# A change to a kernel

A Trainium2 kernel in raw Bass. Each change is traced through the code before it is run; then its result is given, and at the end why.

## The inputs

The reference program's inputs, by name, type and shape:

~~~text
L0_attn_x: float32 [32, 256, 128]
L0_attn_ln_w: float32 [128]
L0_attn_ln_b: float32 [128]
L0_attn_wq: float32 [16, 128, 8]
L0_attn_wk: float32 [16, 128, 8]
L0_attn_wv: float32 [16, 128, 8]
L0_attn_wo: float32 [128, 128]
L0_ffn_W: float32 [128, 128]
L0_ffn_b: float32 [128]
L0_ffn_lora_down: float32 [4, 100]
L0_ffn_lora_up: float32 [50, 4]
L0_ffn_down_aux: float32 [100, 128]
L0_ffn_up_aux: float32 [128, 50]
~~~

## The kernel

This version passes the check below. Parts that the changes do not touch are left out, as marked.

~~~python
from contextlib import ExitStack
import concourse.bass as bass
from concourse import mybir
F32 = mybir.dt.float32
BF16 = mybir.dt.bfloat16
ALU = mybir.AluOpType
ACT = mybir.ActivationFunctionType
P = 128
BATCHES, SEQ, D = 32, 256, 128
HEADS = 16
HD = D // HEADS
NB = SEQ // P
PARTS = 3
PART_ROWS = PARTS * HD
SPLIT_ROWS = PARTS * PART_ROWS
MAX_PARTS = 2
SCORE_ROWS = SPLIT_ROWS + MAX_PARTS
GROUP = 4
GROUPS = HEADS // GROUP
HALF = HEADS // 2
VW = P // GROUP
PW = SEQ + P
EPS = 1e-5
SCALE = float(HD) ** -0.5
LOWEST = -3.0e38
RING = 3
FIRST, LAST = -4, BATCHES + 2
LOOP_FROM = 4
LOOP_TO = LOOP_FROM + (BATCHES - 5 - LOOP_FROM) // RING * RING
RANK, DDIM, UDIM = 4, 100, 50
class Iteration:
    def __init__(self, eng, base, u, cache):
        self.eng, self.base, self.u, self.cache = eng, base, u, cache
        self.static = isinstance(base, int)
    def runs(self, offset):
        return not self.static or 0 <= self.base + self.u + offset < BATCHES
    def batch(self, offset):
        return self.base + (self.u + offset)
    def ring(self, offset):
        return ((self.base if self.static else LOOP_FROM) + self.u + offset) % RING
    def done(self, offset, per=1):
        c = self.u + offset + 1
        if self.static:
            return per * min(max(0, self.base + c), BATCHES)
        if (c, per) not in self.cache:
            self.cache[c, per] = self.eng.snap((self.base + c) * per if per > 1 else self.base + c)
        return self.cache[c, per]
def iterate(eng, step):
    for it in range(FIRST, LOOP_FROM):
        step(Iteration(eng, it, 0, {}))
    with eng.Fori(LOOP_FROM, LOOP_TO - RING + 1, RING) as base:
        cache = {}
        for u in range(RING):
            step(Iteration(eng, base, u, cache))
    for it in range(LOOP_TO, LAST + 1):
        step(Iteration(eng, it, 0, {}))
def build(nc, x, ln_w, ln_b, wq, wk, wv, wo, w_t, bias, down_t, up_t, down_aux, up_aux_t, out):
    with ExitStack() as ctx:
        def sb(name, shape, dt=F32):
            return ctx.enter_context(nc.sbuf_tensor(name, shape, dt))
        def sem(name):
            return ctx.enter_context(nc.semaphore(name))
        def sems(name, n):
            return [sem(f"{name}{i}") for i in range(n)]
        max_bank = [ctx.enter_context(nc.psum_tensor(f"max_bank{i}", [P, 512], F32)) for i in range(2)]
        score_bank = [ctx.enter_context(nc.psum_tensor(f"score_bank{i}", [P, 512], F32)) for i in range(2)]
        pv_bank = [ctx.enter_context(nc.psum_tensor(f"pv_bank{i}", [P, 512], F32)) for i in range(2)]
        bank6 = ctx.enter_context(nc.psum_tensor("bank6", [P, 512], F32))
        bank7 = ctx.enter_context(nc.psum_tensor("bank7", [P, 512], F32))
        ident = sb("ident", [P, P])
        ident_b = sb("ident_b", [P, P], BF16)
        causal = sb("causal", [P, SEQ])
        ones_row = sb("ones_row", [1, P])
        wq_s, wk_s, wv_s, wo_s = (sb(n, [P, D]) for n in ("wq_s", "wk_s", "wv_s", "wo_s"))
# ... lines 75 to 79 left out
        down_s, up_s = sb("down_s", [DDIM, RANK]), sb("up_s", [RANK, UDIM])
        daux_s, uaux_s = sb("daux_s", [DDIM, D]), sb("uaux_s", [UDIM, D])
        low1, low2 = sb("low1", [RANK, D]), sb("low2", [UDIM, D])
        zero_rows = sb("zero_rows", [MAX_PARTS * HEADS, SEQ], BF16)
        xa = sb("xa", [P, NB, D])
        power = sb("power", [P, NB])
        st1, mv1, ve1, rs1 = sb("st1", [P, NB, 6]), sb("mv1", [P, NB, 2]), sb("ve1", [P, NB]), sb("rs1", [P, NB])
        xhat = sb("xhat", [P, NB, D])
        yT = sb("yT", [P, SEQ])
        parts = sb("parts", [P, PARTS, 2, SEQ], BF16)
        rest = sb("rest", [P, 2, SEQ])
        v_ext = [sb(f"v_ext{i}", [P, NB, HEADS, VW]) for i in range(RING)]
        qx = [sb(f"qx{i}", [P, HEADS, SEQ], BF16) for i in range(RING)]
        kx = [sb(f"kx{i}", [P, HEADS, SEQ], BF16) for i in range(RING)]
        rowmax = [sb(f"rowmax{i}", [P, NB, HALF]) for i in range(2)]
        mpart = [sb(f"mpart{i}", [P, NB, MAX_PARTS, HALF], BF16) for i in range(2)]
        mT = [sb(f"mT{i}", [MAX_PARTS * HALF, SEQ], BF16) for i in range(2)]
        probs = sb("probs", [P, HEADS, 2 * SEQ])
        pv_s = [sb(f"pv_s{i}", [P, SEQ]) for i in range(2)]
        rden = [sb(f"rden{i}", [P, NB, GROUP]) for i in range(2)]
# ... lines 100 to 108 left out
        f = sb("f", [P, NB, D])
        st3, mv3, ve3, rs3 = sb("st3", [P, NB, 6]), sb("mv3", [P, NB, 2]), sb("ve3", [P, NB]), sb("rs3", [P, NB])
        y = sb("y", [P, NB, D])
        q_rows = nc.dram_tensor("q_rows", [(PART_ROWS + MAX_PARTS) * HEADS, SEQ], BF16).ap()
        k_rows = nc.dram_tensor("k_rows", [(2 * PARTS - 1) * P, SEQ], BF16).ap()
        s_w = sem("weights_loaded")
        s_const = sem("constants_made")
        s_zero = sem("zero_rows_made_and_stored")
        s_const2 = sem("buffers_filled")
        s_low = sem("low_rank_product")
        s_lowc = sem("low_rank_copied")
        s_xa, s_xr, s_st = sem("xa_loaded"), sem("xr_loaded"), sem("y_stored")
        s_nm3 = sem("shift3")
        s_ve1, s_ve2, s_ve3 = (sem(f"variance_plus_eps{i}") for i in (1, 2, 3))
        s_stat1, s_mv1, s_rs1, s_xhat = sem("stats1"), sem("mean_var1"), sem("rstd1"), sem("xhat_ready")
        s_xT, s_yT = sem("xT_in_bank6"), sem("yT_ready")
        s_qk, s_p1, s_rest, s_p2, s_p3 = (sem("qk_in_bank6"), sem("parts1_ready"), sem("rest_ready"),
                                          sem("parts2_ready"), sem("parts3_ready"))
        s_q_stored = sem("q_stored")
        s_stored = sem("k_stored")
        s_expand = sem("heads_expanded")
        s_v, s_vx = sem("v_in_bank6"), sem("v_ext_ready")
        s_mscore, s_mread = sems("max_scores_in_bank_h", HEADS), sems("row_max_of_h", HEADS)
        s_mp1, s_mp2 = sems("max_part1_", 2), sems("max_part2_", 2)
        s_mTp, s_mT = sems("maxT_in_bank", 2), sems("maxT_ready", 2)
        s_mrow = sems("max_rows_loaded", 2)
        s_score, s_exp = sems("scores_in_bank_h", HEADS), sems("exp_of_h", HEADS)
        s_mask = sems("probs_masked_group", GROUPS)
# ... lines 137 to 140 left out
        s_stat2, s_mv2, s_rs2, s_nm2, s_x1 = sem("stats2"), sem("mean_var2"), sem("rstd2"), sem("shift2"), sem("x1_ready")
        s_x1b, s_x1T, s_x1Ts = sem("x1_plus_bias"), sem("x1T_in_bank6"), sem("x1T_ready")
        s_ff, s_f = sem("linear_in_bank6"), sem("f_ready")
        s_stat3, s_mv3, s_rs3, s_y = sem("stats3"), sem("mean_var3"), sem("rstd3"), sem("y_ready")
        weights = [(wq_s, wq), (wk_s, wk), (wv_s, wv), (wo_s, wo), (w_raw, w_t), (lnw_s, ln_w), (lnb_s, ln_b),
                   (bias_row, bias), (down_s, down_t), (up_s, up_t), (daux_s, down_aux), (uaux_s, up_aux_t)]
        N_W = 16 * len(weights)
        N_CONST = 7
        EXPAND = 16 * 2 * PARTS
        STORES = 16 * 2
        MAX_ROWS = 16 * MAX_PARTS
        s_passed = {e: sem(f"waits_passed_{e}") for e in ("sp", "pool", "dve")}
        def alone(eng, name):
            eng.sem_inc(s_passed[name], 1)
        block = ctx.enter_context(nc.Block())
        def rows(dram, batch):
            return dram[bass.ds(batch, 1), :, :].rearrange("o (n p) d -> p (o n) d", p=P)
        @block.sync
        def _(sp):
            sp.dma_start(xa[:, :, :], rows(x, 0)).then_inc(s_xa, 16)
            for tile, dram in weights:
                sp.dma_start(tile[:, :], dram[:, :]).then_inc(s_w, 16)
            sp.wait_ge(s_zero, 1)
            sp.dma_start(q_rows[PARTS * P:, :], zero_rows[:, :]).then_inc(s_zero, 16)
            sp.wait_ge(s_zero, 17)
            sp.wait_ge(s_const2, 2)
            def store_parts(it):
                for dram, which, first, n, stored in ((q_rows, 0, 0, PARTS, s_q_stored), (k_rows, 1, 0, PARTS, s_stored),
                                                      (k_rows, 1, PARTS, PARTS - 1, s_stored)):
                    sp.dma_start(dram[first * P:(first + n) * P, :].rearrange("(i p) s -> p i s", p=P),
                                 parts[:, 0:n, which, :]).then_inc(stored, 16)
            def expand(it):
                r = it.ring(2)
                q, k = (t.rearrange("(r h) s -> r h s", h=HEADS) for t in (q_rows, k_rows))
                sp.wait_ge(s_q_stored, it.done(2, 16))
                for turn in range(PARTS):
                    a, n = turn * PART_ROWS, PART_ROWS + (MAX_PARTS if turn == PARTS - 1 else 0)
                    sp.dma_start(qx[r][a:a + n, :, :], q[0:n, :, :]).then_inc(s_expand, 16)
                sp.wait_ge(s_stored, it.done(2, STORES))
                for turn in range(PARTS):
                    a = turn * PART_ROWS
                    sp.dma_start(kx[r][a:a + PART_ROWS, :, :],
                                 k[turn * HD:turn * HD + PART_ROWS, :, :]).then_inc(s_expand, 16)
            def max_rows(it, half, offset):
                sp.wait_ge(s_mT[half], it.done(offset))
                for part in range(MAX_PARTS):
                    sp.dma_start(qx[it.ring(offset)][SPLIT_ROWS + part:SPLIT_ROWS + part + 1,
                                                     half * HALF:(half + 1) * HALF, :],
                                 mT[half][part * HALF:(part + 1) * HALF, :]).then_inc(s_mrow[half], 16)
            def step(it):
                if it.runs(0):
                    max_rows(it, 1, 0)
                if it.runs(2):
                    sp.wait_ge(s_expand, it.done(1, EXPAND))
                    alone(sp, "sp")
                    sp.wait_ge(s_p3, it.done(2))
                    store_parts(it)
                    sp.wait_ge(s_score[HEADS - 1], it.done(-1))
                    alone(sp, "sp")
                    expand(it)
                if it.runs(1):
                    max_rows(it, 0, 1)
                if it.runs(0):
                    sp.wait_ge(s_z, it.done(-1))
                    sp.dma_start(xr[:, :, :], rows(x, it.batch(0))).then_inc(s_xr, 16)
                if it.runs(-3):
                    sp.wait_ge(s_y, it.done(-3))
                    sp.dma_start(rows(out, it.batch(-3)), y[:, :, :]).then_inc(s_st, 16)
                if it.runs(5):
                    sp.wait_ge(s_xhat, it.done(4))
                    sp.dma_start(xa[:, :, :], rows(x, it.batch(5))).then_inc(s_xa, 16)
            iterate(sp, step)
            sp.wait_ge(s_st, 16 * BATCHES)
        @block.gpsimd
        def _(pool):
            for t in kx:
                ins = pool.memset(t[:, :, :], -1.0)
            ins.then_inc(s_const2, 1)
            pool.memset(ident[:, :], 0.0).then_inc(s_const, 1)
            pool.memset(ident_b[:, :], 0.0).then_inc(s_const, 1)
            pool.memset(causal[:, :], 0.0).then_inc(s_const, 1)
            pool.memset(power[:, :], -0.5).then_inc(s_const, 1)
            pool.wait_ge(s_const, 4)
            for m in (ident, ident_b):
                pool.affine_select(out=m[:, :], in_=m[:, :], compare_op=ALU.not_equal, fill=1.0,
                                   base=0, pattern=[[-1, P]], channel_multiplier=1).then_inc(s_const, 1)
            pool.affine_select(out=causal[:, P:SEQ], in_=causal[:, P:SEQ], compare_op=ALU.is_ge, fill=LOWEST,
                               base=0, pattern=[[-1, P]], channel_multiplier=1).then_inc(s_const, 1)
            def split_max(it, half, offset):
                pool.wait_ge(s_mread[half * HALF + HALF - 1], it.done(offset))
                pool.wait_ge(s_mTp[half], it.done(offset - 1))
                alone(pool, "pool")
                pool.tensor_copy(mpart[half][:, :, 0, :], rowmax[half][:, :, :]).then_inc(s_mp1[half], 1)
                pool.wait_ge(s_mp1[half], it.done(offset))
                pool.tensor_tensor(mpart[half][:, :, 1, :], rowmax[half][:, :, :], mpart[half][:, :, 0, :],
                                   ALU.subtract).then_inc(s_mp2[half], 1)
            def mask(it, group, offset):
                for h in range(GROUP * group, GROUP * group + GROUP):
                    pool.wait_ge(s_exp[h], it.done(offset))
                alone(pool, "pool")
                t = probs[:, GROUP * group:GROUP * group + GROUP, :].rearrange("p h (c s) -> p (h c) s", s=SEQ)[:, :, 0:P]
                pool.affine_select(out=t, in_=t, compare_op=ALU.is_ge, fill=0.0, base=0,
                                   pattern=[[0, GROUP * NB], [1, P]], channel_multiplier=-1)\
                    .then_inc(s_mask[group], 1)
            def rstd(it, ve, rs, added, signal, offset):
                pool.wait_ge(added, it.done(offset))
                pool.tensor_tensor(rs[:, :], ve[:, :], power[:, :], ALU.pow).then_inc(signal, 1)
            def step(it):
                if it.runs(0):
                    split_max(it, 1, 0)
                if it.runs(-1):
                    mask(it, GROUPS - 1, -1)
                if it.runs(-2):
                    rstd(it, ve2, rs2, s_ve2, s_rs2, -2)
                if it.runs(0):
                    mask(it, 0, 0)
                if it.runs(2):
                    pool.wait_ge(s_p2, it.done(2))
                    pool.tensor_tensor(parts[:, 2, :, :], rest[:, :, :], parts[:, 1, :, :],
                                       ALU.subtract).then_inc(s_p3, 1)
                if it.runs(1):
                    split_max(it, 0, 1)
                if it.runs(0):
                    mask(it, 1, 0)
                if it.runs(-2):
                    pool.wait_ge(s_x1, it.done(-2))
                    pool.wait_ge(s_f, it.done(-3))
                    pool.tensor_tensor(x1b[:, :, :], x1[:, :, :],
                                       bias_s[:, :].rearrange("p (o d) -> p o d", o=1).to_broadcast([P, NB, D]),
                                       ALU.add).then_inc(s_x1b, 1)
                if it.runs(0):
                    mask(it, 2, 0)
                if it.runs(-3):
                    rstd(it, ve3, rs3, s_ve3, s_rs3, -3)
                if it.runs(4):
                    rstd(it, ve1, rs1, s_ve1, s_rs1, 4)
                if it.runs(4):
                    pool.wait_ge(s_rs1, it.done(4))
                    pool.wait_ge(s_xT, it.done(3))
                    alone(pool, "pool")
                    for n in range(NB):
                        ins = pool.tensor_scalar(xhat[:, n, :], xa[:, n, :], mv1[:, n, 0:1], rs1[:, n:n + 1],
                                                 ALU.subtract, ALU.mult)
                    ins.then_inc(s_xhat, 1)
            iterate(pool, step)
        @block.scalar
        def _(act):
            def bank6_and_7(it, h):
# ... lines 289 to 295 left out
                if h == 5 and it.runs(-2):
# ... lines 297 to 299 left out
                    for n in range(NB):
                        ins = act.activation(x1[:, n, :], z[:, n, :], ACT.Identity, bias=nm2[:, n:n + 1],
                                             scale=rs2[:, n:n + 1])
                    ins.then_inc(s_x1, 1)
                if h == 1 and it.runs(2):
                    act.wait_ge(s_qk, it.done(2))
                    act.wait_ge(s_q_stored, it.done(1, 16))
                    act.wait_ge(s_stored, it.done(1, STORES))
                    act.activation(parts[:, 0, :, :], bank6[:, :].rearrange("p (a s) -> p a s", a=2), ACT.Copy)\
                        .then_inc(s_p1, 1)
                if h == 3 and it.runs(0):
                    copy_maxT(it, 1, 0, bank7)
                if h == 5 and it.runs(-1):
                    copy_pv(it, 3, -1)
                if h == 3 and it.runs(2):
                    act.wait_ge(s_rest, it.done(2))
                    act.activation(parts[:, 1, :, :], rest[:, :, :], ACT.Copy).then_inc(s_p2, 1)
                if h == 5 and it.runs(2):
                    act.wait_ge(s_v, it.done(2))
                    act.wait_ge(s_pv[GROUPS - 1], it.done(-1))
                    act.wait_ge(s_const2, 2)
                    act.activation(v_ext[it.ring(2)][:, :, :, 0:HD],
                                   bank6[:, 0:SEQ].rearrange("p (n h e) -> p n h e", n=NB, h=HEADS), ACT.Copy)\
                        .then_inc(s_vx, 1)
                if h == 8 and it.runs(-2):
                    act.wait_ge(s_x1T, it.done(-2))
                    act.wait_ge(s_ff, it.done(-3))
                    act.activation(x1T[:, :], bank6[:, 0:SEQ], ACT.Copy).then_inc(s_x1Ts, 1)
                if h == 9 and it.runs(0):
                    copy_pv(it, 0, 0)
                if h == 11 and it.runs(-1):
                    act.wait_ge(s_aT, it.done(-1))
                    act.wait_ge(s_wo, it.done(-2))
                    act.activation(attnT[:, :], bank7[:, 0:SEQ], ACT.Copy).then_inc(s_aTs, 1)
                if h == 11 and it.runs(1):
                    copy_maxT(it, 0, 1, bank6)
                if h == 13 and it.runs(0):
                    copy_pv(it, 1, 0)
                if h == 15 and it.runs(-3):
                    act.wait_ge(s_nm3, it.done(-3))
                    act.wait_ge(s_st, it.done(-4, 16))
                    for n in range(NB):
                        ins = act.activation(y[:, n, :], f[:, n, :], ACT.Identity, bias=nm3[:, n:n + 1],
                                             scale=rs3[:, n:n + 1])
                    ins.then_inc(s_y, 1)
            def copy_pv(it, group, offset):
                act.wait_ge(s_pv[group], it.done(offset))
                act.wait_ge(s_ot[(group + 2) % GROUPS], it.done(offset if group >= 2 else offset - 1))
                act.activation(pv_s[group % 2][:, :], pv_bank[group % 2][:, 0:SEQ], ACT.Copy)\
                    .then_inc(s_pvs[group], 1)
            def copy_maxT(it, half, offset, bank):
                act.wait_ge(s_mTp[half], it.done(offset))
                act.wait_ge(s_mrow[half], it.done(offset - 1, MAX_ROWS))
                act.activation(mT[half][:, :], bank[:, :].bitcast(BF16)[0:MAX_PARTS * HALF, 0:SEQ], ACT.Copy)\
                    .then_inc(s_mT[half], 1)
            def step(it):
                for h in range(HEADS):
                    if it.runs(0):
                        act.wait_ge(s_score[h], it.done(0))
                        act.wait_ge(s_pv[h // GROUP], it.done(-1))
                        act.activation(probs[:, h, 0:PW], score_bank[h % 2][:, 0:PW], ACT.Exp, scale=SCALE)\
                            .then_inc(s_exp[h], 1)
                    bank6_and_7(it, h)
            act.wait_ge(s_w, N_W)
            iterate(act, step)
        @block.vector
        def _(dve):
            dve.memset(zero_rows[:, :], 0.0).then_inc(s_zero, 1)
            for t in qx:
                dve.memset(t[64:P, :, :].bitcast(F32), 0.0)
            for t in v_ext:
                dve.memset(t[:, :, :, :], 0.0)
            ins = dve.memset(ones_row[:, :], 1.0)
            ins.then_inc(s_lowc, 1)
            dve.wait_ge(s_lowc, 1)
            for t in v_ext:
                ins = dve.memset(t[:, :, :, HD:HD + 1], 1.0)
            ins.then_inc(s_const2, 1)
            dve.wait_ge(s_low, 1)
            dve.tensor_copy(bias_s[:, :], bank6[:, 0:D])
# ... lines 380 to 383 left out
            dve.tensor_tensor(wf_s[:, :], bank7[:, 0:D], w_raw[:, :], ALU.add).then_inc(s_lowc, 1)
            dve.wait_ge(s_const, N_CONST)
            def stats(source, st, signal):
                for n in range(NB):
                    ins = dve.bn_stats(st[:, n, :], source[:, n, :])
                ins.then_inc(signal, 1)
            def aggregate(st, mv, signal):
                for n in range(NB):
                    ins = dve.bn_aggr(mv[:, n, :], st[:, n, :])
                ins.then_inc(signal, 1)
            def add_eps(mv, ve, signal):
                dve.tensor_scalar(ve[:, :], mv[:, :, 1:2].rearrange("p n o -> p (n o)"), EPS, None, ALU.add)\
                    .then_inc(signal, 1)
            def pvT(group):
                return pv_bank[group % 2][:, SEQ:2 * SEQ].rearrange("p (n g w) -> p n g w", n=NB, g=GROUP)
            def reciprocal(it, group, offset):
                dve.wait_ge(s_ot[group], it.done(offset))
                dve.reciprocal(rden[group % 2][:, :, :], pvT(group)[:, :, :, HD]).then_inc(s_rden[group], 1)
            def divide(it, group, offset):
                dve.wait_ge(s_rden[group], it.done(offset))
                if group == 0:
                    dve.wait_ge(s_aT, it.done(offset - 1))
                o = attn[:, :, group * GROUP * HD:(group + 1) * GROUP * HD].rearrange("p n (g e) -> p n g e", g=GROUP)
                dve.tensor_tensor(o, pvT(group)[:, :, :, 0:HD],
                                  rden[group % 2][:, :, :].rearrange("p n (g o) -> p n g o", o=1).to_broadcast([P, NB, GROUP, HD]),
                                  ALU.mult).then_inc(s_norm[group], 1)
            NORMS = {4: (2, -1), 8: (3, -1), 12: (0, 0), 0: (1, -1)}
            def shift(mv, rs, nm, signal):
                dve.scalar_tensor_tensor(out=nm[:, :], in0=mv[:, :, 0:1].rearrange("p n o -> p (n o)"), scalar=-1.0,
                                         in1=rs[:, :], op0=ALU.mult, op1=ALU.mult).then_inc(signal, 1)
            def side(it, h):
# ... lines 415 to 433 left out
                    shift(mv2, rs2, nm2, s_nm2)
                if h == 2 and it.runs(2):
                    dve.wait_ge(s_p1, it.done(2))
                    dve.wait_ge(s_p3, it.done(1))
                    dve.tensor_tensor(rest[:, :, :], bank6[:, :].rearrange("p (a s) -> p a s", a=2),
                                      parts[:, 0, :, :], ALU.subtract).then_inc(s_rest, 1)
                if h == 7 and it.runs(-3):
                    dve.wait_ge(s_ff, it.done(-3))
                    dve.wait_ge(s_x1b, it.done(-3))
# ... lines 443 to 468 left out
            def step(it):
                for h in range(HEADS):
                    group, offset = NORMS.get(h, (None, 0))
                    if group is not None and it.runs(offset):
                        reciprocal(it, group, offset)
                    if it.runs(1):
                        half, c = h // HALF, h % HALF
                        dve.wait_ge(s_mscore[h], it.done(1))
                        if c == 0:
                            dve.wait_ge(s_mp2[half], it.done(0))
                        alone(dve, "dve")
                        for n, (a, b) in enumerate(((0, P), (P, PW))):
                            ins = dve.tensor_tensor_reduce(max_bank[h % 2][:, a:b], max_bank[h % 2][:, a:b],
                                                           causal[:, SEQ - (b - a):SEQ], 1.0, LOWEST, ALU.add, ALU.max,
                                                           rowmax[half][:, n, c:c + 1])
                        ins.then_inc(s_mread[h], 1)
                    if group is not None and it.runs(offset):
                        divide(it, group, offset)
                    side(it, h)
            iterate(dve, step)
        @block.tensor
        def _(pe):
            pe.wait_ge(s_w, N_W)
            pe.wait_ge(s_lowc, 1)
            pe.matmul(bank6[:, 0:D], ones_row[:, :], bias_row[:, :], start=True, stop=True)
            pe.matmul(bank7[0:RANK, 0:D], down_s[:, :], daux_s[:, :], start=True, stop=True).then_inc(s_low, 1)
            pe.wait_ge(s_lowc, 2)
            pe.matmul(bank7[0:UDIM, 0:D], up_s[:, :], low1[:, :], start=True, stop=True).then_inc(s_low, 1)
            pe.wait_ge(s_lowc, 3)
            pe.matmul(bank7[:, 0:D], low2[:, :], uaux_s[:, :], start=True, stop=True).then_inc(s_low, 1)
            pe.wait_ge(s_lowc, 4)
            pe.wait_ge(s_const, N_CONST)
            pe.wait_ge(s_const2, 2)
            def max_scores(it, h):
                q, k = qx[it.ring(1)], kx[it.ring(1)]
                if h == 0:
                    pe.wait_ge(s_expand, it.done(1, EXPAND))
                pe.wait_ge(s_mread[(h - 2) % HEADS], it.done(1 if h >= 2 else 0))
                bank = max_bank[h % 2]
                pe.matmul(bank[:, 0:P], q[:, h, 0:P], k[:, h, 0:P], start=True, stop=True)
                pe.matmul(bank[:, P:PW], q[:, h, P:SEQ], k[:, h, 0:SEQ],
                          start=True, stop=True).then_inc(s_mscore[h], 1)
            def scores(it, h):
                q, k = qx[it.ring(0)], kx[it.ring(0)]
                if h % HALF == 0:
                    pe.wait_ge(s_mrow[h // HALF], it.done(0, MAX_ROWS))
                pe.wait_ge(s_exp[(h - 2) % HEADS], it.done(0 if h >= 2 else -1))
                bank = score_bank[h % 2]
                pe.matmul(bank[:, 0:SEQ], k[:, h, 0:P], q[:, h, :], start=True, stop=True)
                pe.matmul(bank[:, SEQ:PW], k[:, h, P:SEQ], q[:, h, P:SEQ],
                          start=True, stop=True).then_inc(s_score[h], 1)
            def pv(it, group, offset, n):
                r = it.ring(offset)
                if n == 0:
                    pe.wait_ge(s_mask[group], it.done(offset))
                    pe.wait_ge(s_norm[(group + 2) % GROUPS], it.done(offset if group >= 2 else offset - 1))
                    if group == 0:
                        pe.wait_ge(s_vx, it.done(offset))
                for g in range(GROUP):
                    h = GROUP * group + g
                    bank = pv_bank[group % 2][VW * g:VW * g + VW, :]
                    ins = pe.matmul(bank[:, n * P:SEQ], v_ext[r][:, n, h, :],
                                    probs[:, h, 0:SEQ] if n == 0 else probs[:, h, SEQ:PW],
                                    start=(n == 0), stop=(n == NB - 1), skip_group_check=True)
                if n == NB - 1:
                    ins.then_inc(s_pv[group], 1)
            def transpose2(bank, source, signal, at=0):
                for n in range(NB):
                    ins = pe.transpose(bank[:, at + n * P:at + n * P + P], source(n), ident[:, :])
                ins.then_inc(signal, 1)
            def pv_transpose(it, group, offset):
                pe.wait_ge(s_pvs[group], it.done(offset))
                transpose2(pv_bank[group % 2], lambda n: pv_s[group % 2][:, n * P:n * P + P], s_ot[group], at=SEQ)
            def max_transpose(it, half, offset, bank):
                pe.wait_ge(s_mp2[half], it.done(offset))
                for n in range(NB):
                    ins = pe.transpose(bank[:, :].bitcast(BF16)[0:MAX_PARTS * HALF, n * P:n * P + P],
                                       mpart[half][:, n, :, :].rearrange("p a h -> p (a h)"), ident_b[:, :])
                ins.then_inc(s_mTp[half], 1)
            def linear(bank, source, weight, signal):
                for n in range(NB):
                    ins = pe.matmul(bank[:, n * D:n * D + D], source[:, n * P:n * P + P], weight[:, :],
                                    start=True, stop=True)
                ins.then_inc(signal, 1)
            def in_bank6(it, h):
                if h == 0 and it.runs(2):
                    pe.wait_ge(s_yT, it.done(2))
                    pe.matmul(bank6[:, 0:SEQ], wq_s[:, :], yT[:, :], start=True, stop=True)
                    pe.matmul(bank6[:, SEQ:2 * SEQ], wk_s[:, :], yT[:, :], start=True, stop=True).then_inc(s_qk, 1)
                if h == 4 and it.runs(2):
                    pe.wait_ge(s_rest, it.done(2))
                    linear(bank6, yT, wv_s, s_v)
                if h == 8 and it.runs(-2):
                    pe.wait_ge(s_vx, it.done(2))
# ... lines 563 to 595 left out
            PVS = {3: (3, -1, 0), 4: (3, -1, 1), 7: (0, 0, 0), 8: (0, 0, 1), 11: (1, 0, 0), 12: (1, 0, 1),
                   15: (2, 0, 0), 0: (2, -1, 1)}
            PVTS = {7: (3, -1), 11: (0, 0), 15: (1, 0), 3: (2, -1)}
            def step(it):
                for h in range(HEADS):
                    if it.runs(1):
                        max_scores(it, h)
                    if it.runs(0):
                        scores(it, h)
                    if h in PVS:
                        group, offset, n = PVS[h]
                        if it.runs(offset):
                            pv(it, group, offset, n)
                    if h in PVTS:
                        group, offset = PVTS[h]
                        if it.runs(offset):
                            pv_transpose(it, group, offset)
                    in_bank6(it, h)
                    in_bank7(it, h)
            iterate(pe, step)
def kernel(**inputs):
    import numpy as np
    import concourse.bacc as bacc
    from concourse.bass_utils import run_bass_kernel_spmd
    def of(name):
        return np.asarray(inputs[name])
    def heads_inner(w):
        return w.transpose(1, 2, 0).reshape(D, D)
    arrays = {
        "x": of("L0_attn_x"),
        "ln_w": of("L0_attn_ln_w").reshape(D, 1),
        "ln_b": of("L0_attn_ln_b").reshape(D, 1),
        "wq": heads_inner(of("L0_attn_wq")),
        "wk": heads_inner(of("L0_attn_wk")),
        "wv": of("L0_attn_wv").transpose(1, 0, 2).reshape(D, D),
# ... lines 631 to 640 left out
    args = [nc.dram_tensor(k, a.shape, mybir.dt.from_np(a.dtype), kind="ExternalInput").ap() for k, a in arrays.items()]
    out = nc.dram_tensor("out", (BATCHES, SEQ, D), F32, kind="ExternalOutput").ap()
# ... lines 643 to 646 left out
~~~

## The check

Each version is built for the chip and then run in the instruction-level simulator with its race detector on. The run must end, and the outputs must be finite and agree with the reference within bounds. A version can fail by a data race, a semaphore race, a deadlock, NaN or inf, wrong values, a read of memory that it has not written, or a refusal by the build. The simulator fills memory that was never written with NaN and refuses most reads of bytes that still belong to an earlier tile.

## Change 1, to the kernel above

~~~diff
--- before.py
+++ after.py
@@ -3,6 +3,7 @@
 from concourse import mybir
 F32 = mybir.dt.float32
 BF16 = mybir.dt.bfloat16
+F32R = mybir.dt.float32r
 ALU = mybir.AluOpType
 ACT = mybir.ActivationFunctionType
 P = 128
@@ -10,11 +11,15 @@
 HEADS = 16
 HD = D // HEADS
 NB = SEQ // P
-PARTS = 3
-PART_ROWS = PARTS * HD
-SPLIT_ROWS = PARTS * PART_ROWS
+PARTS = 2
+PROD = PARTS * PARTS
+PROD_ROWS = PROD * HD
 MAX_PARTS = 2
-SCORE_ROWS = SPLIT_ROWS + MAX_PARTS
+MAX_K = PROD_ROWS + MAX_PARTS
+SCORE_K = MAX_K + MAX_PARTS
+SIDES = 2
+SIDE = P // SIDES
+PAIRS = HEADS // SIDES
 GROUP = 4
 GROUPS = HEADS // GROUP
 HALF = HEADS // 2
@@ -68,7 +73,6 @@
         bank6 = ctx.enter_context(nc.psum_tensor("bank6", [P, 512], F32))
         bank7 = ctx.enter_context(nc.psum_tensor("bank7", [P, 512], F32))
         ident = sb("ident", [P, P])
-        ident_b = sb("ident_b", [P, P], BF16)
         causal = sb("causal", [P, SEQ])
         ones_row = sb("ones_row", [1, P])
         wq_s, wk_s, wv_s, wo_s = (sb(n, [P, D]) for n in ("wq_s", "wk_s", "wv_s", "wo_s"))
@@ -80,20 +84,18 @@
         down_s, up_s = sb("down_s", [DDIM, RANK]), sb("up_s", [RANK, UDIM])
         daux_s, uaux_s = sb("daux_s", [DDIM, D]), sb("uaux_s", [UDIM, D])
         low1, low2 = sb("low1", [RANK, D]), sb("low2", [UDIM, D])
-        zero_rows = sb("zero_rows", [MAX_PARTS * HEADS, SEQ], BF16)
         xa = sb("xa", [P, NB, D])
         power = sb("power", [P, NB])
         st1, mv1, ve1, rs1 = sb("st1", [P, NB, 6]), sb("mv1", [P, NB, 2]), sb("ve1", [P, NB]), sb("rs1", [P, NB])
         xhat = sb("xhat", [P, NB, D])
         yT = sb("yT", [P, SEQ])
-        parts = sb("parts", [P, PARTS, 2, SEQ], BF16)
-        rest = sb("rest", [P, 2, SEQ])
+        parts = sb("parts", [P, PARTS, 2, SEQ], F32R)
         v_ext = [sb(f"v_ext{i}", [P, NB, HEADS, VW]) for i in range(RING)]
-        qx = [sb(f"qx{i}", [P, HEADS, SEQ], BF16) for i in range(RING)]
-        kx = [sb(f"kx{i}", [P, HEADS, SEQ], BF16) for i in range(RING)]
+        qx = [sb(f"qx{i}", [P, PAIRS, SEQ], F32R) for i in range(RING)]
+        kx = [sb(f"kx{i}", [P, PAIRS, SEQ], F32R) for i in range(RING)]
         rowmax = [sb(f"rowmax{i}", [P, NB, HALF]) for i in range(2)]
-        mpart = [sb(f"mpart{i}", [P, NB, MAX_PARTS, HALF], BF16) for i in range(2)]
-        mT = [sb(f"mT{i}", [MAX_PARTS * HALF, SEQ], BF16) for i in range(2)]
+        mpart = [sb(f"mpart{i}", [P, NB, SIDES, MAX_PARTS, HALF // SIDES], F32R) for i in range(2)]
+        mT = [sb(f"mT{i}", [MAX_PARTS * HALF, SEQ], F32R) for i in range(2)]
         probs = sb("probs", [P, HEADS, 2 * SEQ])
         pv_s = [sb(f"pv_s{i}", [P, SEQ]) for i in range(2)]
         rden = [sb(f"rden{i}", [P, NB, GROUP]) for i in range(2)]
@@ -109,11 +111,8 @@
         f = sb("f", [P, NB, D])
         st3, mv3, ve3, rs3 = sb("st3", [P, NB, 6]), sb("mv3", [P, NB, 2]), sb("ve3", [P, NB]), sb("rs3", [P, NB])
         y = sb("y", [P, NB, D])
-        q_rows = nc.dram_tensor("q_rows", [(PART_ROWS + MAX_PARTS) * HEADS, SEQ], BF16).ap()
-        k_rows = nc.dram_tensor("k_rows", [(2 * PARTS - 1) * P, SEQ], BF16).ap()
         s_w = sem("weights_loaded")
         s_const = sem("constants_made")
-        s_zero = sem("zero_rows_made_and_stored")
         s_const2 = sem("buffers_filled")
         s_low = sem("low_rank_product")
         s_lowc = sem("low_rank_copied")
@@ -122,10 +121,7 @@
         s_ve1, s_ve2, s_ve3 = (sem(f"variance_plus_eps{i}") for i in (1, 2, 3))
         s_stat1, s_mv1, s_rs1, s_xhat = sem("stats1"), sem("mean_var1"), sem("rstd1"), sem("xhat_ready")
         s_xT, s_yT = sem("xT_in_bank6"), sem("yT_ready")
-        s_qk, s_p1, s_rest, s_p2, s_p3 = (sem("qk_in_bank6"), sem("parts1_ready"), sem("rest_ready"),
-                                          sem("parts2_ready"), sem("parts3_ready"))
-        s_q_stored = sem("q_stored")
-        s_stored = sem("k_stored")
+        s_qk, s_p1, s_p2 = sem("qk_in_bank6"), sem("high_parts_ready"), sem("low_parts_ready")
         s_expand = sem("heads_expanded")
         s_v, s_vx = sem("v_in_bank6"), sem("v_ext_ready")
         s_mscore, s_mread = sems("max_scores_in_bank_h", HEADS), sems("row_max_of_h", HEADS)
@@ -145,10 +141,9 @@
         weights = [(wq_s, wq), (wk_s, wk), (wv_s, wv), (wo_s, wo), (w_raw, w_t), (lnw_s, ln_w), (lnb_s, ln_b),
                    (bias_row, bias), (down_s, down_t), (up_s, up_t), (daux_s, down_aux), (uaux_s, up_aux_t)]
         N_W = 16 * len(weights)
-        N_CONST = 7
-        EXPAND = 16 * 2 * PARTS
-        STORES = 16 * 2
-        MAX_ROWS = 16 * MAX_PARTS
+        N_CONST = 5
+        EXPAND = 16 * 2 * PROD * SIDES
+        MAX_ROWS = 16 * SIDES
         s_passed = {e: sem(f"waits_passed_{e}") for e in ("sp", "pool", "dve")}
         def alone(eng, name):
             eng.sem_inc(s_passed[name], 1)
@@ -160,43 +155,27 @@
             sp.dma_start(xa[:, :, :], rows(x, 0)).then_inc(s_xa, 16)
             for tile, dram in weights:
                 sp.dma_start(tile[:, :], dram[:, :]).then_inc(s_w, 16)
-            sp.wait_ge(s_zero, 1)
-            sp.dma_start(q_rows[PARTS * P:, :], zero_rows[:, :]).then_inc(s_zero, 16)
-            sp.wait_ge(s_zero, 17)
-            sp.wait_ge(s_const2, 2)
-            def store_parts(it):
-                for dram, which, first, n, stored in ((q_rows, 0, 0, PARTS, s_q_stored), (k_rows, 1, 0, PARTS, s_stored),
-                                                      (k_rows, 1, PARTS, PARTS - 1, s_stored)):
-                    sp.dma_start(dram[first * P:(first + n) * P, :].rearrange("(i p) s -> p i s", p=P),
-                                 parts[:, 0:n, which, :]).then_inc(stored, 16)
+            sp.wait_ge(s_const2, 3)
             def expand(it):
                 r = it.ring(2)
-                q, k = (t.rearrange("(r h) s -> r h s", h=HEADS) for t in (q_rows, k_rows))
-                sp.wait_ge(s_q_stored, it.done(2, 16))
-                for turn in range(PARTS):
-                    a, n = turn * PART_ROWS, PART_ROWS + (MAX_PARTS if turn == PARTS - 1 else 0)
-                    sp.dma_start(qx[r][a:a + n, :, :], q[0:n, :, :]).then_inc(s_expand, 16)
-                sp.wait_ge(s_stored, it.done(2, STORES))
-                for turn in range(PARTS):
-                    a = turn * PART_ROWS
-                    sp.dma_start(kx[r][a:a + PART_ROWS, :, :],
-                                 k[turn * HD:turn * HD + PART_ROWS, :, :]).then_inc(s_expand, 16)
+                for i in range(PROD):
+                    for a in range(SIDES):
+                        to, of = slice(a * SIDE + i * HD, a * SIDE + (i + 1) * HD), slice(a * SIDE, (a + 1) * SIDE)
+                        sp.dma_start(qx[r][to, :, :].bitcast(F32), parts[of, i // PARTS, 0, :].bitcast(F32)).then_inc(s_expand, 16)
+                        sp.dma_start(kx[r][to, :, :].bitcast(F32), parts[of, i % PARTS, 1, :].bitcast(F32)).then_inc(s_expand, 16)
             def max_rows(it, half, offset):
                 sp.wait_ge(s_mT[half], it.done(offset))
-                for part in range(MAX_PARTS):
-                    sp.dma_start(qx[it.ring(offset)][SPLIT_ROWS + part:SPLIT_ROWS + part + 1,
-                                                     half * HALF:(half + 1) * HALF, :],
-                                 mT[half][part * HALF:(part + 1) * HALF, :]).then_inc(s_mrow[half], 16)
+                pairs = slice(half * (PAIRS // 2), (half + 1) * (PAIRS // 2))
+                for a in range(SIDES):
+                    sp.dma_start(qx[it.ring(offset)][a * SIDE + MAX_K:a * SIDE + SCORE_K, pairs, :].bitcast(F32),
+                                 mT[half][a * HALF:(a + 1) * HALF, :].bitcast(F32)).then_inc(s_mrow[half], 16)
             def step(it):
                 if it.runs(0):
                     max_rows(it, 1, 0)
                 if it.runs(2):
-                    sp.wait_ge(s_expand, it.done(1, EXPAND))
-                    alone(sp, "sp")
-                    sp.wait_ge(s_p3, it.done(2))
-                    store_parts(it)
                     sp.wait_ge(s_score[HEADS - 1], it.done(-1))
                     alone(sp, "sp")
+                    sp.wait_ge(s_p2, it.done(2))
                     expand(it)
                 if it.runs(1):
                     max_rows(it, 0, 1)
@@ -214,26 +193,25 @@
         @block.gpsimd
         def _(pool):
             for t in kx:
-                ins = pool.memset(t[:, :, :], -1.0)
+                ins = pool.memset(t[:, :, :].bitcast(F32), -1.0)
             ins.then_inc(s_const2, 1)
             pool.memset(ident[:, :], 0.0).then_inc(s_const, 1)
-            pool.memset(ident_b[:, :], 0.0).then_inc(s_const, 1)
             pool.memset(causal[:, :], 0.0).then_inc(s_const, 1)
             pool.memset(power[:, :], -0.5).then_inc(s_const, 1)
-            pool.wait_ge(s_const, 4)
-            for m in (ident, ident_b):
-                pool.affine_select(out=m[:, :], in_=m[:, :], compare_op=ALU.not_equal, fill=1.0,
-                                   base=0, pattern=[[-1, P]], channel_multiplier=1).then_inc(s_const, 1)
+            pool.wait_ge(s_const, 3)
+            pool.affine_select(out=ident[:, :], in_=ident[:, :], compare_op=ALU.not_equal, fill=1.0,
+                               base=0, pattern=[[-1, P]], channel_multiplier=1).then_inc(s_const, 1)
             pool.affine_select(out=causal[:, P:SEQ], in_=causal[:, P:SEQ], compare_op=ALU.is_ge, fill=LOWEST,
                                base=0, pattern=[[-1, P]], channel_multiplier=1).then_inc(s_const, 1)
             def split_max(it, half, offset):
                 pool.wait_ge(s_mread[half * HALF + HALF - 1], it.done(offset))
                 pool.wait_ge(s_mTp[half], it.done(offset - 1))
                 alone(pool, "pool")
-                pool.tensor_copy(mpart[half][:, :, 0, :], rowmax[half][:, :, :]).then_inc(s_mp1[half], 1)
+                m = rowmax[half][:, :, :].rearrange("p n (a j) -> p (n a) j", a=SIDES)
+                high, low = (mpart[half][:, :, :, i, :].rearrange("p n a j -> p (n a) j") for i in range(MAX_PARTS))
+                pool.tensor_copy(high, m).then_inc(s_mp1[half], 1)
                 pool.wait_ge(s_mp1[half], it.done(offset))
-                pool.tensor_tensor(mpart[half][:, :, 1, :], rowmax[half][:, :, :], mpart[half][:, :, 0, :],
-                                   ALU.subtract).then_inc(s_mp2[half], 1)
+                pool.tensor_tensor(low, m, high.bitcast(F32), ALU.subtract).then_inc(s_mp2[half], 1)
             def mask(it, group, offset):
                 for h in range(GROUP * group, GROUP * group + GROUP):
                     pool.wait_ge(s_exp[h], it.done(offset))
@@ -254,10 +232,6 @@
                     rstd(it, ve2, rs2, s_ve2, s_rs2, -2)
                 if it.runs(0):
                     mask(it, 0, 0)
-                if it.runs(2):
-                    pool.wait_ge(s_p2, it.done(2))
-                    pool.tensor_tensor(parts[:, 2, :, :], rest[:, :, :], parts[:, 1, :, :],
-                                       ALU.subtract).then_inc(s_p3, 1)
                 if it.runs(1):
                     split_max(it, 0, 1)
                 if it.runs(0):
@@ -303,21 +277,17 @@
                     ins.then_inc(s_x1, 1)
                 if h == 1 and it.runs(2):
                     act.wait_ge(s_qk, it.done(2))
-                    act.wait_ge(s_q_stored, it.done(1, 16))
-                    act.wait_ge(s_stored, it.done(1, STORES))
+                    act.wait_ge(s_expand, it.done(1, EXPAND))
                     act.activation(parts[:, 0, :, :], bank6[:, :].rearrange("p (a s) -> p a s", a=2), ACT.Copy)\
                         .then_inc(s_p1, 1)
                 if h == 3 and it.runs(0):
                     copy_maxT(it, 1, 0, bank7)
                 if h == 5 and it.runs(-1):
                     copy_pv(it, 3, -1)
-                if h == 3 and it.runs(2):
-                    act.wait_ge(s_rest, it.done(2))
-                    act.activation(parts[:, 1, :, :], rest[:, :, :], ACT.Copy).then_inc(s_p2, 1)
                 if h == 5 and it.runs(2):
                     act.wait_ge(s_v, it.done(2))
                     act.wait_ge(s_pv[GROUPS - 1], it.done(-1))
-                    act.wait_ge(s_const2, 2)
+                    act.wait_ge(s_const2, 3)
                     act.activation(v_ext[it.ring(2)][:, :, :, 0:HD],
                                    bank6[:, 0:SEQ].rearrange("p (n h e) -> p n h e", n=NB, h=HEADS), ACT.Copy)\
                         .then_inc(s_vx, 1)
@@ -350,7 +320,7 @@
             def copy_maxT(it, half, offset, bank):
                 act.wait_ge(s_mTp[half], it.done(offset))
                 act.wait_ge(s_mrow[half], it.done(offset - 1, MAX_ROWS))
-                act.activation(mT[half][:, :], bank[:, :].bitcast(BF16)[0:MAX_PARTS * HALF, 0:SEQ], ACT.Copy)\
+                act.activation(mT[half][:, :], bank[0:MAX_PARTS * HALF, 0:SEQ], ACT.Copy)\
                     .then_inc(s_mT[half], 1)
             def step(it):
                 for h in range(HEADS):
@@ -364,9 +334,9 @@
             iterate(act, step)
         @block.vector
         def _(dve):
-            dve.memset(zero_rows[:, :], 0.0).then_inc(s_zero, 1)
             for t in qx:
-                dve.memset(t[64:P, :, :].bitcast(F32), 0.0)
+                ins = dve.memset(t[:, :, :].bitcast(F32), 0.0)
+            ins.then_inc(s_const2, 1)
             for t in v_ext:
                 dve.memset(t[:, :, :, :], 0.0)
             ins = dve.memset(ones_row[:, :], 1.0)
@@ -434,9 +404,8 @@
                     shift(mv2, rs2, nm2, s_nm2)
                 if h == 2 and it.runs(2):
                     dve.wait_ge(s_p1, it.done(2))
-                    dve.wait_ge(s_p3, it.done(1))
-                    dve.tensor_tensor(rest[:, :, :], bank6[:, :].rearrange("p (a s) -> p a s", a=2),
-                                      parts[:, 0, :, :], ALU.subtract).then_inc(s_rest, 1)
+                    dve.tensor_tensor(parts[:, 1, :, :], bank6[:, :].rearrange("p (a s) -> p a s", a=2),
+                                      parts[:, 0, :, :].bitcast(F32), ALU.subtract).then_inc(s_p2, 1)
                 if h == 7 and it.runs(-3):
                     dve.wait_ge(s_ff, it.done(-3))
                     dve.wait_ge(s_x1b, it.done(-3))
@@ -473,6 +442,7 @@
                         reciprocal(it, group, offset)
                     if it.runs(1):
                         half, c = h // HALF, h % HALF
+                        at = c % SIDES * (HALF // SIDES) + c // SIDES
                         dve.wait_ge(s_mscore[h], it.done(1))
                         if c == 0:
                             dve.wait_ge(s_mp2[half], it.done(0))
@@ -480,7 +450,7 @@
                         for n, (a, b) in enumerate(((0, P), (P, PW))):
                             ins = dve.tensor_tensor_reduce(max_bank[h % 2][:, a:b], max_bank[h % 2][:, a:b],
                                                            causal[:, SEQ - (b - a):SEQ], 1.0, LOWEST, ALU.add, ALU.max,
-                                                           rowmax[half][:, n, c:c + 1])
+                                                           rowmax[half][:, n, at:at + 1])
                         ins.then_inc(s_mread[h], 1)
                     if group is not None and it.runs(offset):
                         divide(it, group, offset)
@@ -498,24 +468,27 @@
             pe.matmul(bank7[:, 0:D], low2[:, :], uaux_s[:, :], start=True, stop=True).then_inc(s_low, 1)
             pe.wait_ge(s_lowc, 4)
             pe.wait_ge(s_const, N_CONST)
-            pe.wait_ge(s_const2, 2)
+            pe.wait_ge(s_const2, 3)
+            def operands(it, offset, h, n_rows):
+                a = h % SIDES * SIDE
+                return (t[it.ring(offset)][a:a + n_rows, h // SIDES, :] for t in (qx, kx))
             def max_scores(it, h):
-                q, k = qx[it.ring(1)], kx[it.ring(1)]
+                q, k = operands(it, 1, h, MAX_K)
                 if h == 0:
                     pe.wait_ge(s_expand, it.done(1, EXPAND))
                 pe.wait_ge(s_mread[(h - 2) % HEADS], it.done(1 if h >= 2 else 0))
                 bank = max_bank[h % 2]
-                pe.matmul(bank[:, 0:P], q[:, h, 0:P], k[:, h, 0:P], start=True, stop=True)
-                pe.matmul(bank[:, P:PW], q[:, h, P:SEQ], k[:, h, 0:SEQ],
+                pe.matmul(bank[:, 0:P], q[:, 0:P], k[:, 0:P], start=True, stop=True)
+                pe.matmul(bank[:, P:PW], q[:, P:SEQ], k[:, 0:SEQ],
                           start=True, stop=True).then_inc(s_mscore[h], 1)
             def scores(it, h):
-                q, k = qx[it.ring(0)], kx[it.ring(0)]
+                q, k = operands(it, 0, h, SCORE_K)
                 if h % HALF == 0:
                     pe.wait_ge(s_mrow[h // HALF], it.done(0, MAX_ROWS))
                 pe.wait_ge(s_exp[(h - 2) % HEADS], it.done(0 if h >= 2 else -1))
                 bank = score_bank[h % 2]
-                pe.matmul(bank[:, 0:SEQ], k[:, h, 0:P], q[:, h, :], start=True, stop=True)
-                pe.matmul(bank[:, SEQ:PW], k[:, h, P:SEQ], q[:, h, P:SEQ],
+                pe.matmul(bank[:, 0:SEQ], k[:, 0:P], q[:, :], start=True, stop=True)
+                pe.matmul(bank[:, SEQ:PW], k[:, P:SEQ], q[:, P:SEQ],
                           start=True, stop=True).then_inc(s_score[h], 1)
             def pv(it, group, offset, n):
                 r = it.ring(offset)
@@ -542,8 +515,9 @@
             def max_transpose(it, half, offset, bank):
                 pe.wait_ge(s_mp2[half], it.done(offset))
                 for n in range(NB):
-                    ins = pe.transpose(bank[:, :].bitcast(BF16)[0:MAX_PARTS * HALF, n * P:n * P + P],
-                                       mpart[half][:, n, :, :].rearrange("p a h -> p (a h)"), ident_b[:, :])
+                    ins = pe.transpose(bank[0:MAX_PARTS * HALF, n * P:n * P + P],
+                                       mpart[half][:, n, :, :, :].rearrange("p a i j -> p (a i j)").bitcast(F32),
+                                       ident[:, :])
                 ins.then_inc(s_mTp[half], 1)
             def linear(bank, source, weight, signal):
                 for n in range(NB):
@@ -556,7 +530,7 @@
                     pe.matmul(bank6[:, 0:SEQ], wq_s[:, :], yT[:, :], start=True, stop=True)
                     pe.matmul(bank6[:, SEQ:2 * SEQ], wk_s[:, :], yT[:, :], start=True, stop=True).then_inc(s_qk, 1)
                 if h == 4 and it.runs(2):
-                    pe.wait_ge(s_rest, it.done(2))
+                    pe.wait_ge(s_p2, it.done(2))
                     linear(bank6, yT, wv_s, s_v)
                 if h == 8 and it.runs(-2):
                     pe.wait_ge(s_vx, it.done(2))
@@ -620,7 +594,7 @@
     def of(name):
         return np.asarray(inputs[name])
     def heads_inner(w):
-        return w.transpose(1, 2, 0).reshape(D, D)
+        return w.reshape(PAIRS, SIDES, D, HD).transpose(2, 1, 3, 0).reshape(D, D)
     arrays = {
         "x": of("L0_attn_x"),
         "ln_w": of("L0_attn_ln_w").reshape(D, 1),
~~~

### Trace

1. Hunks in order.
 - Constants: PARTS=2, PROD=4, PROD_ROWS=32, MAX_K=34, SCORE_K=36, SIDES=2, SIDE=64, PAIRS=8.
 - Tiles: `ident_b`, `zero_rows`, `rest`, `q_rows`, `k_rows` go; `parts`, `qx`, `kx`, `mpart`, `mT` become F32R.
 - Semaphores: `s_zero`, `s_rest`, `s_p3`, `s_q_stored`, `s_stored` go; N_CONST=5, EXPAND=256, MAX_ROWS=32.
 - SP: 16 SBUF-to-SBUF DMAs per batch replace the DRAM round trip; `max_rows` is re-indexed.
 - Pool: constants and `split_max` change; the third part goes.
 - ACT: `parts[:, 0]` waits on `s_expand`; `copy_maxT` reads fp32.
 - DVE: whole-tile `qx` memset, low part written directly, new `at` index.
 - PE: `operands`, fp32 transposes, `s_p2` wait. Host: `heads_inner` permuted.

2. Does the weight order match the expansion? `reshape(PAIRS, SIDES, D, HD).transpose(2, 1, 3, 0)` gives column side*64 + e*8 + pair, with head = 2*pair + side. The DMA source is 64 partitions of `parts` by 256; the destination is 8 partitions by 8 pairs by 256. Both hold 16384 elements, and source partition e*8+pair lands on partition e, pair `pair`. PE takes `a = h % SIDES * SIDE` and `h // SIDES`. For h=5: base 64, pair 2; the host put head 5 at side 1, pair 2. It agrees.

3. Are all products formed? i=0..3 gives q parts 0,0,1,1 and k parts 0,1,0,1 at rows 0, 8, 16, 24 of each side. These fill rows 0..31, the full (hi+lo)(hi+lo) product. Rows 32, 33 hold q=0 from the memset and k=-1, contributing 0. No DMA touches them: `expand` ends at row 31 and `max_rows` starts at 34.

4. Do the maxima land on the right heads? For c=5, half=1 (h=13): at = 1*4+2 = 6. `split_max` views 8 columns as (a j): side 1, j 2. `mpart` strides are n 16, a 8, i 4, j 1, so (n a) merges with stride 8. Its transpose row is a*8+i*4+j. `max_rows` sends rows a*8..a*8+7 to partitions a*64+34..35 and pairs 4..7: part i, pair 4+2=6. Head 13 is side 1, pair 6. The k value there is -1, so `scores` subtracts high plus low. `max_scores` stops at row 33, so an old maximum from a previous ring use is not read.

5. Who fills the rows first? DVE memsets all `qx` rows and Pool all `kx` rows, both through F32 bitcasts. `s_const2` gets one from Pool, one after `qx`, one after `v_ext`; PE, SP and ACT wait for 3, the total, so no subset can meet it. `s_const`: ident, causal and power give 3, Pool waits 3, two selects give 5, equal to N_CONST. `N_W` is unchanged.

6. Can `parts` be overwritten while being expanded? ACT at iteration b waits `s_expand >= (b+2)*256`, all of batches up to b+1, before `parts[:, 0]`. DVE writes `parts[:, 1]` after `s_p1`, hence after the same wait. Each batch gives 4*2*2 DMAs of 16 = 256. First trip b=-2: the wait is for 0. At b=-1 it is 256, which SP issued in its step -2. At b=29 it is 31*256=7936, all earlier batches. Closed by `act.wait_ge(s_expand, it.done(1, EXPAND))`.

7. SP lost its own `s_expand` wait. Can increments of two batches mix? The DMAs of batch b+2 follow `sp.wait_ge(s_p2, it.done(2))`; that increment follows `s_p1` for b+2, which follows the ACT wait of step 6. The previous batch is fully counted before any new increment. The Trainium skill (DMA bandwidth and descriptors) warns that only the full count shows all data landed, and that DMAs sharing a semaphore can fill each other's count; here every wait takes the whole total of issued batches, so the warning is met.

8. Ring reuse: batch b+2 uses slot (b+2)%3, the slot of b-1. SP waits `s_score[15]` for b-1. PE reached it after `s_expand` and both `s_mrow` waits for b-1, so earlier reads and DMA writes of the slot are finished. In the loop, base=4, u=1: batch 7, slot 1, last held batch 4. Good.

9. Bank6: ACT reads q,k, then DVE after `s_p1`; PE's v product waits `s_p2`. This orders both reads before the overwrite. The removed DVE `s_p3` wait guarded `rest`, which is gone. Could DVE have leaned on `s_p3` for Pool's progress? At h=0 it waits `s_mp2[0]` for batch b, which Pool raised later in the same step b-1 than the old `s_p3` of b+1. Nothing printed is lost.

10. Max transposes now cover columns 0..255 in fp32, 1 KiB, where bf16 covered 512 bytes. Output [16, 128] twice, input [128, 16], identity fp32: dtypes agree. The calls and bank waits are in left-out lines of `in_bank6` and `in_bank7`. Other printed users of these banks touch the same bank and quadrant, so they already excluded the old transposes. `mpart` reuse waits `s_mTp`; `mT` reuse waits `s_mrow` for 32 per batch, two DMAs of 16. Good.

11. Row tiles: K=34 or 36 starting at partition 0 or 64. Does a bank see two row tiles? The Trainium skill's PSUM page says that writes of different row tiles into one bank and quadrant collide. Even heads use base 0 and bank 0, odd heads base 64 and bank 1, in both `max_bank` and `score_bank`. No mix among these products. Both operands start at the same partition.

12. Operand legality. DMAs bitcast both sides to F32, so no cast is asked of SP; the DMA page says that a float32r destination would cast, which is SWDGE only. DVE takes one PSUM input and one SBUF input; Pool touches SBUF only. PE operands are both F32R and outputs fp32, at most 384 columns over two products. Whether the build demands that F32R bytes come from a rounding writer the Trainium skill does not say; `parts` and `mT` are written as F32R by engines, and the raw fills are 0 and -1.

13. Precision: the high part is written as F32R, the low is the fp32 difference. Four products keep both parts. An error in a maximum scales numerator and denominator alike. Values should stay near the reference.

14. Deadlock: at b, ACT h=1 needs the expansion issued in SP step b-1, which needs `s_score[15]` of b-2 and `s_p2` of b+1, produced at ACT and DVE step b-1. SP step b starts with `s_mT[1]` from ACT h=3, after h=1. No cycle. Space: qx and kx keep 8192 bytes per tile; the total shrinks.

15. No printed line leads to a failure. The riskiest access is the ACT overwrite of `parts[:, 0]` under the asynchronous expansion, closed by the `s_expand` wait. The remaining risk is a build rule on F32R producers or unseen bank waits. The forecast is a pass.

Verdict before the run: it passes the check (chance of passing: 78 in 100).

### Result

The version passed the check.

## Why change 1 passed

A near version failed with a data race:

~~~text
RaceCondition: Serialization hazard (Pool instruction with Q7 core 0 writing SBUF partitions 32-47 then Pool instruction with Q7 core 2 writing SBUF partitions 32-47): the earlier instruction is Pool instruction #9 and engine Pool is only synchronized with Pool instructions through #4 when the current instruction issues; two Q7 cores both reading, or both writing, the same 16 SBUF partitions at the same time can corrupt data and hang the Pool engine (seen on trn2 hardware). Make the Pool engine wait for the earlier instruction's completion before it issues the current one.
Earlier instruction:
[cut]
~~~

From that version to this one:

~~~diff
--- before.py
+++ after.py
@@ -194,6 +194,5 @@
         def _(pool):
             for t in kx:
-                for a in range(SIDES):
-                    ins = pool.memset(t[a * SIDE + PROD_ROWS:(a + 1) * SIDE, :, :].bitcast(F32), -1.0)
+                ins = pool.memset(t[:, :, :].bitcast(F32), -1.0)
             ins.then_inc(s_const2, 1)
             pool.memset(ident[:, :], 0.0).then_inc(s_const, 1)
@@ -337,6 +336,5 @@
         def _(dve):
             for t in qx:
-                for a in range(SIDES):
-                    ins = dve.memset(t[a * SIDE + PROD_ROWS:(a + 1) * SIDE, :, :].bitcast(F32), 0.0)
+                ins = dve.memset(t[:, :, :].bitcast(F32), 0.0)
             ins.then_inc(s_const2, 1)
             for t in v_ext:
~~~

The riskiest place is the first Pool fill. Cores are counted from an operand's start partition.

The near version filled `t[a * SIDE + PROD_ROWS:(a + 1) * SIDE, :, :]`, partitions 32 to 63 and 96 to 127. With start 32, core 0 writes 32 to 47. A following instruction that starts at 0 gives those partitions to core 2, and no Pool wait stands between. The message names exactly cores 0 and 2 on 32-47. The likely later instruction is `pool.memset(ident[:, :], 0.0)`; the message as printed does not name it.

`pool.memset(t[:, :, :].bitcast(F32), -1.0)` starts at 0 and spans all 128 partitions, as do the other printed Pool compute operands. Each core therefore keeps its own 16 partitions throughout. The kernel before the change used the same whole-tile range for `kx`, which protected it too.

Filling rows 0 to 31 as well costs no order: SP reaches `expand` only after `sp.wait_ge(s_const2, 3)`, so the copies land over a finished fill.

The trace in hindsight. The forecast was right. Step 5 came closest: it checked that the whole fills finish before any reader through the total of 3, but it never asked which Q7 core writes which partitions, the point on which the near version failed. EXPAND 256, the 7936 at b=29, slot 1 for batch 7 and the shrinking space total all recount. Step 10 rested partly on left-out bank waits, and step 12 left a builder rule on F32R producers open; the pass shows only that neither stops this version in this build and simulator. Behaviour on a chip is not run.

To carry over. When a Pool fill is narrowed to a partition range that does not start at 0, count its Q7 cores from that start and compare them with the neighbouring Pool instructions; where two cores meet on the same 16 partitions, look for a wait by Pool between them.
